# A change to a kernel

A Trainium2 kernel in raw Bass. Each change is traced through the code before it is run; then its result is given, and at the end why.

## The inputs

The reference program's inputs, by name, type and shape:

~~~text
L0_attn_hidden_states: float32 [8, 512, 128]
L0_attn_Wq: float32 [128, 128]
L0_attn_bq: float32 [128]
L0_attn_Wk: float32 [128, 128]
L0_attn_bk: float32 [128]
L0_attn_Wv: float32 [128, 128]
L0_attn_bv: float32 [128]
L0_attn_Wo: float32 [384, 128]
L0_attn_bo: float32 [128]
L0_attn_Wg: float32 [128, 3]
L0_attn_bg: float32 [3]
L0_attn_Wc: float32 [512, 128]
L0_attn_bc: float32 [128]
L0_attn_Ws: float32 [128, 1]
L0_attn_bs: float32 [1]
L0_ffn_Wq: float32 [1024, 128]
L0_ffn_keys: float32 [8, 32, 2, 64]
L0_ffn_W_down: float32 [8192, 128]
L0_ffn_W_up: float32 [8192, 128]
~~~

## The kernel

This version passes the check below. Parts that the changes do not touch are left out, as marked.

~~~python
from contextlib import ExitStack
import concourse.bass as bass
from concourse import mybir
from concourse.alu_op_type import AluOpType as ALU
F32 = mybir.dt.float32
BF16 = mybir.dt.bfloat16
ACT = mybir.ActivationFunctionType
AX_X = mybir.AxisListType.X
P = 128
RATIO = 4
SELECT_K = 64
WINDOW = 32
STEP_W = WINDOW // 2
N_HEADS = 16
COMP, SEL, WIN = range(3)
HEADS = 8
# ... lines 17 to 21 left out
PAIRS = [(5, 0), (6, 0), (7, 0), (0, 7), (0, 6), (0, 5), (0, 4), (0, 3), (0, 2), (0, 1), (2, 0),
# ... lines 23 to 26 left out
CANDS = len(PAIRS)
THIRDS = CANDS - 1 - 2 * SLOTS
TWO = 2 * CANDS
# ... lines 30 to 39 left out
    for at, (i, j) in enumerate(PAIRS):
# ... lines 41 to 54 left out
def program(nc, x, wq, bq, wk, bk, wv, bv, wo, bo, wg, bg, wc, bc, ws, bs,
            ffn_wq, ffn_keys, ffn_down, ffn_up, out):
    B, L, D = x.shape
    assert D == P and L % P == 0 and B % 2 == 0
    TB = L // P
    TILES = B * TB
    BLOCKS = L // RATIO
    WPT = P // WINDOW
    WKEYS = STEP_W * (WPT - 1) + WINDOW
    WTOK = STEP_W * WPT * (TB - 1) + WKEYS
    CS = BLOCKS + SELECT_K
    LAST = 2
    SCALE = float((D // N_HEADS) ** -0.5)
# ... lines 68 to 70 left out
    with ctx:
# ... lines 72 to 75 left out
        def sem(name):
            return ctx.enter_context(nc.semaphore(name))
# ... lines 78 to 81 left out
        c_bank = bank("c_bank")
        f_bank = bank("f_bank")
        t_bank = bank("t_bank")
# ... lines 85 to 95 left out
        bq_sb, bqs_sb, bk_sb, bv_sb, bc_sb = (sb(n, [P, 1]) for n in ("bq_sb", "bqs_sb", "bk_sb", "bv_sb", "bc_sb"))
# ... lines 97 to 109 left out
        order = sb("order", [P, HEADS, CANDS], BF16)
# ... lines 111 to 113 left out
        x_sb = sb("x_sb", [P, TILES, D])
# ... lines 115 to 119 left out
        geluT = sb("geluT", [TWO, TILES * P])
# ... lines 121 to 136 left out
        kw, vw = (sb(n, [P, WTOK]) for n in ("kw", "vw"))
        xsel = sb("xsel", [SELECT_K, D])
        csT = sb("csT", [P, CS])
        qcs, kcs, vcs = (sb(n, [P, CS]) for n in ("qcs", "kcs", "vcs"))
# ... lines 141 to 153 left out
        s_norm = [sb(f"s_norm{i}", [P, TB, D]) for i in range(2)]
        top = [sb(f"top{i}", [P, VECS, TOPK]) for i in range(2)]
        rest = sb("rest", [P, VECS, KEYS])
        topT = sb("topT", [P, 2 * P])
        gap = [sb(f"gap{i}", [P, HEADS, CANDS]) for i in range(3)]
        slot_gap = sb("slot_gap", [P, HEADS, SLOTS])
        last8 = [sb(f"last8_{i}", [P, HEADS, 8]) for i in range(2)]
        past = sb("past", [P, HEADS, CANDS])
        side = sb("side", [P, HEADS, CANDS], BF16)
        key = sb("key", [P, HEADS, CANDS], BF16)
# ... lines 164 to 167 left out
        drop = sb("drop", [P, HEADS, CANDS])
        den = [sb(f"den{i}", [P, HEADS]) for i in range(2)]
        rden = [sb(f"rden{i}", [P, HEADS]) for i in range(2)]
        prob = [sb(f"prob{i}", [P, HEADS, CANDS]) for i in range(2)]
        wgt = [sb(f"wgt{i}", [P, HEADS, CANDS]) for i in range(2)]
        c_sb = sb("c_sb", [TWO, L])
        actT = sb("actT", [TWO, L])
        tanh_f = sb("tanh_f", [P, TB, D])
        tanh1_f = sb("tanh1_f", [P, TB, D])
        half_f = sb("half_f", [P, TB, D])
        y1 = sb("y1", [P, TB, D])
        y3 = sb("y3", [P, TB, D])
        y_sb = sb("y_sb", [P, TB, D])
# ... lines 181 to 186 left out
        keysT_ready, keysT_out, fold_ready, sim_w_done, expert_of_done, experts_ready, experts_in = (
            sem(n) for n in ("keysT_ready", "keysT_out", "fold_ready", "sim_w_done", "expert_of_done", "experts_ready",
                             "experts_in"))
        gaps_step, gaps_of_done = sem("gaps_step"), sem("gaps_of_done")
        stats1, mean1, norm1_ready, xn_done = (
            sem("stats1"), sem("mean1"), sem("norm1_ready"), [sem("xn_done_even"), sem("xn_done_odd")])
        pool_step = sem("pool_step")
        xt_full, xt_out, side_full, side_out = (sem(n) for n in ("xt_full", "xt_out", "side_full", "side_out"))
        zw_done, z_ready, z_done, gate_ready = (sem(n) for n in ("zw_done", "z_ready", "z_done", "gate_ready"))
        unit_full, unit_out = sem("unit_full"), sem("unit_out")
        sim_ready, sim_top8, sim_used, top_done = sem("sim_ready"), sem("sim_top8"), sem("sim_used"), sem("top_done")
        topT_ready, topT_out, gap_ready, gap_out = (sem(n) for n in ("topT_ready", "topT_out", "gap_ready", "gap_out"))
        slot_gap_done, last8_done, past_done, side_done = (
            sem(n) for n in ("slot_gap_done", "last8_done", "past_done", "side_done"))
        key_done, slot_key_done, key8_done, over_done = (
# ... lines 202 to 209 stand in the diff
            sem(n) for n in ("sel_step", "rank_out", "rankT_ready", "rankT_out", "pick_done"))
        gate_exp, gate_step, gate_sig, gate_inv = (sem(n) for n in ("gate_exp", "gate_step", "gate_sig", "gate_inv"))
        s_ready, max_done, p_exp, rinv_done, rgate_done, p_scaled = (
            sem(n) for n in ("s_ready", "max_done", "p_exp", "rinv_done", "rgate_done", "p_scaled"))
        out_ready, sums2, mean2, squares2, norm2_step, norm2_ready, s_done = (
            sem(n) for n in ("out_ready", "sums2", "mean2", "squares2", "norm2_step", "norm2_ready", "s_done"))
        y_step, y_free, y_done, y_stored = sem("y_step"), sem("y_free"), sem("y_done"), sem("y_stored")
# ... lines 217 to 227 left out
        out_v = out.rearrange("b (t p) d -> p (b t) d", p=P)
# ... lines 229 to 233 left out
        WINDOWS = stage(0, 1, 5)
        SELECTED = stage(1, 3, 6)
        SCORED = stage(1, 3, 6)
        VALUES = stage(2, 3, 6)
        EXPS = stage(2, 4, 7)
        OUT = stage(3, 5, 8)
        MOMENTS = stage(4, 5, 8)
# ... lines 241 to 243 left out
        def _(sp):
# ... lines 245 to 253 left out
            for dst, src in ((wq_sb, wq), (wk_sb, wk), (wv_sb, wv)):
                sp.dma_start(dst[:, :], src[:, :]).then_inc(w_late, 16)
            for dst, src in ((bq_sb, bq), (bk_sb, bk), (bv_sb, bv), (bc_sb, bc)):
                sp.dma_start(dst[:, :], src.rearrange("(n a) -> n a", a=1)).then_inc(w_late, 16)
            sp.dma_start(wc_sb[:, :, :], wc.rearrange("(r p) n -> p r n", p=P)).then_inc(w_late, 16)
            sp.dma_start(wo_sb[:, :, :], wo.rearrange("(r p) n -> p r n", p=P)).then_inc(w_late, 16)
            for j in range(TB):
                sp.dma_start(vww[WKEYS:WKEYS + 1, j, :], bo.rearrange("(a n) -> a n", a=1)).then_inc(w_late, 16)
            sp.wait_ge(consts, CONSTS)
            sp.dma_start(pT_win[WKEYS:WKEYS + 1, :, :], ones_row[:, :].rearrange("a (t p) -> a t p", t=TB)
                         ).then_inc(w_late, 16)
            def store_y(b):
# ... lines 266 to 275 stand in the diff
            sp.dma_start(out_v[:, TILES - LAST:TILES, :], y_sb[:, TB - LAST:TB, :]).then_inc(y_stored, 16)
            sp.wait_ge(y_stored, 16 * (B + 1))
        @block.gpsimd
        def _(pool):
            steps = [0]
            def step(ins):
# ... lines 282 to 303 left out
            for g, (b0, b1) in enumerate(NORM_GROUPS):
# ... lines 305 to 314 left out
                for b in range(b0, b1):
                    if b in POOL_NORMS:
                        for t in range(TB * b, TB * b + TB):
                            last = nc.gpsimd.tensor_scalar(xn_all[:, t, :], x_sb[:, t, :], rstd1[:, t:t + 1],
                                                           nmr1[:, t:t + 1], ALU.mult, ALU.add)
                        last.then_inc(xn_done[b % 2], 1)
            def past_of(n):
                pool.wait_ge(last8_done, n + 1)
                if n >= 1:
                    pool.wait_ge(side_done, n)
# ... lines 325 to 330 stand in the diff
                    pool.wait_ge(out_by_done, n)
                nc.gpsimd.tensor_tensor(over[:, :, :], key[:, :, :],
                                        key8[:, :, 7:8].to_broadcast([P, HEADS, CANDS]),
# ... lines 334 to 340 stand in the diff
            def weigh(n):
                d = n % 2
                pool.wait_ge(rden_done, n + 1)
                if n >= 2:
                    pool.wait_ge(c_ready, n - 1)
                nc.gpsimd.tensor_tensor(wgt[d][:, :, :], prob[d][:, :, :],
                                        rden[d][:, :].unsqueeze(2).to_broadcast([P, HEADS, CANDS]),
                                        ALU.mult).then_inc(wgt_done, 1)
# ... lines 349 to 385 left out
            def norm2(b):
                pool.wait_ge(squares2, b + 1)
                nc.gpsimd.tensor_scalar(var2[:, :], sq2[:, :], 1.0 / D, 4e-6, ALU.mult, ALU.add).then_inc(norm2_step, 1)
                pool.wait_ge(norm2_step, 2 * b + 1)
                nc.gpsimd.tensor_tensor(rstd2[:, :], var2[:, :], neg_half[:, 0:TB], ALU.pow).then_inc(norm2_step, 1)
                pool.wait_ge(norm2_step, 2 * b + 2)
                nc.gpsimd.tensor_tensor(nmr2[:, :], nmean2[:, :], rstd2[:, :], ALU.mult).then_inc(norm2_ready, 1)
            def gate_silu(b):
                pool.wait_ge(f_out, b + 1)
                if b >= 1:
                    pool.wait_ge(y_step, 2 * b)
                nc.gpsimd.tensor_tensor(y1[:, :, :], tanh1_f[:, :, :], half_f[:, :, :], ALU.mult).then_inc(y_step, 1)
            def gate_attention(b):
                pool.wait_ge(y_step, 2 * b + 1)
                pool.wait_ge(s_done, b + 1)
                if b >= 1:
                    pool.wait_ge(y_done, b)
                nc.gpsimd.tensor_tensor(y3[:, :, :], y1[:, :, :], s_norm[b % 2][:, :, :],
                                        ALU.mult).then_inc(y_step, 1)
            def add_input(b):
                pool.wait_ge(y_step, 2 * b + 2)
                pool.wait_ge(y_free, b + 1)
                nc.gpsimd.tensor_tensor(y_sb[:, :, :], y3[:, :, :], x_sb[:, bass.ts(b, TB), :],
# ... lines 409 to 420 stand in the diff
                if n >= 1:
                    past_of(n - 1)
# ... lines 423 to 425 left out
                    normalise_gates()
                if n in MOMENTS:
# ... lines 428 to 447 stand in the diff
            for half in range(2):
                act.dma_start(fwq_sb[half * DKEY:(half + 1) * DKEY, :, :],
                              ffn_wq[bass.ts(half, HEADS * DKEY), :].rearrange("(h c) d -> c h d", h=HEADS)
# ... lines 451 to 464 left out
            for b in range(B):
                act.wait_ge(xt_full, b + 1)
                nc.scalar.activation(xT_all[:, bass.ts(b, L)], scratch[b % 2][:, :], ACT.Copy).then_inc(xt_out, 1)
                if b == 0:
                    act.wait_ge(consts, 1)
                    act.wait_ge(zw_in, 16 * ZW_DMAS)
                    for r in range(B):
                        last = nc.scalar.activation(zw_rows[:, r, :, r], zw_sb[:, :], ACT.Copy)
# ... lines 473 to 485 stand in the diff
                                     ACT.Gelu).then_inc(side_out, 1)
            act.wait_ge(w_late, 16 * LATE_DMAS)
            nc.scalar.activation(bqs_sb[:, :], bq_sb[:, :], ACT.Copy, scale=SCALE).then_inc(bqs_done, 1)
            act.wait_ge(bqs_done, 1)
            act.wait_ge(gate_ready, 1)
# ... lines 491 to 505 stand in the diff
                    act.wait_ge(key_done, n)
                nc.scalar.activation(side[:, :, :], past[:, :, :], ACT.Sign).then_inc(side_done, 1)
            def out_by_of(n):
                act.wait_ge(over_done, n + 1)
                if n >= 1:
                    act.wait_ge(drop_done, n)
                nc.scalar.activation(out_by[:, :, :], over[:, :, :], ACT.Relu, scale=OUT_SCALE).then_inc(out_by_done, 1)
            def exps(n):
                d = n % 2
                act.wait_ge(drop_done, n + 1)
                if n >= 2:
                    act.wait_ge(wgt_done, n - 1)
                    act.wait_ge(rden_done, n - 1)
                for h in range(HEADS):
# ... lines 520 to 525 stand in the diff
                    src = scratch[k % 2][0:dst.shape[0], cols:cols + dst.shape[1]]
                    if bias is None:
                        last = nc.scalar.activation(dst, src, ACT.Copy)
                    else:
                        last = nc.scalar.activation(dst, src, ACT.Identity, bias=bias[:, 0:1], scale=scale)
                last.then_inc(unit_out, 1)
            def row_sums(b):
                act.wait_ge(out_ready, b + 1)
                for j in range(TB):
                    last = nc.scalar.activation(spare[:, 0, j, :], out_bank[:, bass.ts(j, D)], ACT.Identity,
                                                accum_out=sum2[:, j:j + 1])
                last.then_inc(sums2, 1)
            def row_squares(b):
                act.wait_ge(sums2, b + 1)
                nc.scalar.activation(nmean2[:, :], sum2[:, :], ACT.Copy, scale=-1.0 / D).then_inc(mean2, 1)
                act.wait_ge(mean2, b + 1)
                for j in range(TB):
                    last = nc.scalar.activation(spare[:, 1, j, :], out_bank[:, bass.ts(j, D)], ACT.Square,
                                                bias=nmean2[:, j:j + 1], accum_out=sq2[:, j:j + 1])
                last.then_inc(squares2, 1)
            def norm_attention(b):
# ... lines 547 to 552 left out
                last.then_inc(s_done, 1)
            def weights_out(b):
                act.wait_ge(c_ready, TB * b + TB)
                if b >= 1:
                    act.wait_ge(act_done, b)
                nc.scalar.activation(c_sb[:, :], c_bank[0:TWO, :], ACT.Copy).then_inc(c_out, 1)
            def silu_parts(b):
                act.wait_ge(f_ready, b + 1)
                if b >= 1:
# ... lines 562 to 584 stand in the diff
            def attention_exps(b):
                act.wait_ge(max_done, b + 1)
                for g in range(TB):
                    nc.scalar.activation(p_win[:, g, :], s_bank[:, bass.ts(g, WKEYS)], ACT.Exp,
# ... lines 589 to 591 left out
                nc.scalar.activation(p_cs[0:SELECT_K, BLOCKS:CS],
                                     s_bank[0:SELECT_K, TB * WKEYS + BLOCKS:TB * WKEYS + CS], ACT.Exp,
                                     bias=nmax[0:SELECT_K, TB + 1:TB + 2],
                                     accum_out=rsum[0:SELECT_K, TB + 1:TB + 2]).then_inc(p_exp, 1)
            def take_probs(b):
# ... lines 597 to 664 stand in the diff
            def stats_of(src, st, mv, counter, before, done):
                for j in range(TB):
# ... lines 667 to 710 left out
            def invert_sums(n):
                d = n % 2
                dve.wait_ge(den_done, n + 1)
                if n >= 2:
                    dve.wait_ge(wgt_done, n - 1)
                nc.vector.reciprocal(rden[d][:, :], den[d][:, :]).then_inc(rden_done, 1)
# ... lines 717 to 725 left out
            def strike_8(n, q):
# ... lines 727 to 737 left out
            def next_8(n, h):
                dve.wait_ge(sim_used, 2 * n + 1 + h)
                for v in range(h * HALF_V, (h + 1) * HALF_V):
                    last = nc.vector.max(top[n % 2][:, v, 8:16], rest[:, v, :])
                last.then_inc(top_done, 1)
            def gaps_of_pairs(n):
                dve.wait_ge(gap_out, n + 1)
                if n >= 1:
                    dve.wait_ge(last8_done, n)
                first = t_bank[:, 0:HEADS * CANDS].rearrange("p (h c) -> p h c", c=CANDS)[:, :, 0:SLOTS]
                nc.vector.tensor_tensor(slot_gap[:, :, :], first, gap[n % 3][:, :, SLOTS:2 * SLOTS],
                                        ALU.min).then_inc(slot_gap_done, 1)
            def gaps_of_thirds(n):
                dve.wait_ge(slot_gap_done, 2 * n + 1)
                nc.vector.tensor_tensor(slot_gap[:, :, 0:THIRDS], slot_gap[:, :, 0:THIRDS],
                                        gap[n % 3][:, :, 2 * SLOTS:CANDS - 1], ALU.min).then_inc(slot_gap_done, 1)
            def last_gaps(n):
                dve.wait_ge(slot_gap_done, 2 * n + 2)
                if n >= 2:
                    dve.wait_ge(past_done, n - 1)
# ... lines 758 to 771 stand in the diff
                                        ALU.min).then_inc(slot_key_done, 1)
            def keys_of_thirds(n):
                dve.wait_ge(slot_key_done, 2 * n + 1)
                nc.vector.tensor_tensor(slot_key[:, :, 0:THIRDS], slot_key[:, :, 0:THIRDS],
# ... lines 776 to 781 stand in the diff
            def chain(n_done, ins):
                ins.then_inc(sel_step, 1)
                dve.wait_ge(sel_step, n_done)
            def select_tokens(n):
                d = n % 2
                dve.wait_ge(sim_ready, n + 1)
                dve.wait_ge(topT_ready, n - 1)
# ... lines 789 to 792 left out
                for r in range(SELECT_K // 8):
# ... lines 794 to 798 left out
                    last = nc.vector.max(top[d][:, 2 * r + 1, 0:8], sim_bank[d][:, bass.ts(2 * r + 1, KEYS)])
                    if 2 * (r + 1) % HALF_V == 0:
                        last.then_inc(sim_top8, 1)
# ... lines 802 to 812 stand in the diff
                nc.vector.reciprocal(gsig[:, :, :], gexp1[:, :, :]).then_inc(gate_sig, 1)
            def invert_gate_sums():
                dve.wait_ge(gate_step, 4)
                nc.vector.reciprocal(gnorm[:, :], gsum[:, :]).then_inc(gate_inv, 1)
# ... lines 817 to 820 left out
            def inverse_row_sums(b):
                dve.wait_ge(p_exp, b + 1)
                nc.vector.reciprocal(rinv[:, :], rsum[:, :]).then_inc(rinv_done, 1)
# ... lines 824 to 826 left out
            def maxima(b):
# ... lines 828 to 832 left out
                nc.vector.tensor_reduce(nmax[0:SELECT_K, TB + 1:TB + 2],
                                        s_bank[0:SELECT_K, TB * WKEYS + BLOCKS:TB * WKEYS + CS], AX_X, ALU.max,
                                        negate=True).then_inc(max_done, 1)
            def turn(n):
# ... lines 837 to 870 stand in the diff
                    invert_gate_sums()
                if b >= 1 and j == 0:
                    pick_matrix(b)
                if n in EXPS:
# ... lines 875 to 902 stand in the diff
            dve.wait_ge(key8_done, n + 1)
# ... lines 904 to 941 stand in the diff
            last_finish(1, 2)
        @block.tensor
        def _(pe):
# ... lines 945 to 978 left out
            def scores(n):
                pe.wait_ge(xt_out, n // TB + 1)
                if n >= 2:
                    pe.wait_ge(sim_used, 2 * n - 2)
                mm(sim_bank[n % 2][:, :], xT_all[:, bass.ts(n, P)], sim_w[:, :],
                   start=True, stop=True).then_inc(sim_ready, 1)
            def top_columns(n):
                pe.wait_ge(top_done, 2 * n + 2)
                if n >= 1:
                    pe.wait_ge(slot_gap_done, 2 * n - 1)
                for k in range(2):
                    last = nc.tensor.transpose(
                        t_bank[:, bass.ts(k, P)],
                        top[n % 2][:, bass.ts(k, HALF_V), :].rearrange("p v r -> p (v r)"), ident[:, :])
                last.then_inc(topT_ready, 1)
            def pair_gaps(n):
                pe.wait_ge(topT_out, n + 1)
                for k in range(2):
                    last = mm(t_bank[:, bass.ts(k, HALF_H * CANDS)], topT[:, bass.ts(k, P)],
                              gaps_of[:, :, :].rearrange("p h c -> p (h c)"), start=True, stop=True)
                last.then_inc(gap_ready, 1)
# ... lines 1000 to 1032 left out
            def project_selected(b):
# ... lines 1034 to 1072 left out
            def attention_out(b):
# ... lines 1074 to 1089 left out
                        mm(o, pT_cs[0:SELECT_K, 1, :], vwc[0:SELECT_K, 1, :], start=False, stop=False)
                    last = mm(o, pT_win[:, j, :], vww[:, j, :], start=False, stop=True)
# ... lines 1092 to 1098 stand in the diff
                    pair_gaps(n - 1)
                if n in OUT:
                    attention_out(OUT[n])
                if n in WINDOWS:
                    project_windows(WINDOWS[n])
                if n == 1:
                    pe.wait_ge(rank_out, 1)
# ... lines 1106 to 1115 stand in the diff
                    values_out(VALUES[n])
                if b >= 1 and j == 3:
# ... lines 1118 to 1126 left out
            for b in range(B):
                last = logits(b)
                if b == 0:
                    scores(1)
# ... lines 1131 to 1136 stand in the diff
                mm(c_bank[:, 0:TWO], down_sb[:, k, :], expert_of[:, k, :], start=(k == 0), stop=(k == 1))
            for k in range(2):
                mm(c_bank[:, P:P + CANDS], part_id[:, k, :], expert_of[:, k, 0:CANDS], start=(k == 0), stop=(k == 1))
            for k in range(2):
# ... lines 1141 to 1148 stand in the diff
                    for t in range(TB):
                        last = nc.tensor.transpose(z_bank[:, bass.ts(t, 4 * B)], z_sb[:, bass.ts(t, P)],
# ... lines 1151 to 1182 left out
~~~

## The check

Each version is built for the chip and then run in the instruction-level simulator with its race detector on. The run must end, and the outputs must be finite and agree with the reference within bounds. A version can fail by a data race, a semaphore race, a deadlock, NaN or inf, wrong values, a read of memory that it has not written, or a refusal by the build. The simulator fills memory that was never written with NaN and refuses most reads of bytes that still belong to an earlier tile.

## Change 1, to the kernel above

~~~diff
--- before.py
+++ after.py
@@ -202,8 +202,10 @@
             sem(n) for n in ("key_done", "slot_key_done", "key8_done", "over_done"))
         out_by_done, drop_done, den_done, rden_done = (
             sem(n) for n in ("out_by_done", "drop_done", "den_done", "rden_done"))
-        last_kept, last_prob, last_wgt, last_act, last_step, last_done = (
-            sem(n) for n in ("last_kept", "last_prob", "last_wgt", "last_act", "last_step", "last_done"))
+        last_past, last_key, last_kept, last_prob, last_den, last_wgt, last_act = (
+            sem(n) for n in ("last_past", "last_key", "last_kept", "last_prob", "last_den", "last_wgt", "last_act"))
+        late_step, late_done, last_step, last_done = (
+            sem(n) for n in ("late_step", "late_done", "last_step", "last_done"))
         wgt_done, c_ready, c_out = (sem(n) for n in ("wgt_done", "c_ready", "c_out"))
         act_done, f_ready, tanh_done, f_out = sem("act_done"), sem("f_ready"), sem("tanh_done"), sem("f_out")
         sel_step, rank_out, rankT_ready, rankT_out, pick_done = (
@@ -266,10 +268,14 @@
                 sp.wait_ge(y_done, b + 1)
                 sp.dma_start(out_v[:, bass.ts(b, TB), :], y_sb[:, :, :]).then_inc(y_stored, 16)
             sp.sem_inc(y_free, 1)
-            for b in range(B - 1):
+            for b in range(B - 2):
                 store_y(b)
                 sp.wait_ge(y_stored, 16 * (b + 1))
                 sp.sem_inc(y_free, 1)
+            sp.wait_ge(late_done, 1)
+            sp.dma_start(out_v[:, bass.ts(B - 2, TB), :], y_sb[:, :, :]).then_inc(y_stored, 16)
+            sp.wait_ge(y_stored, 16 * (B - 1))
+            sp.sem_inc(y_free, 1)
             sp.wait_ge(last_done, 1)
             sp.dma_start(out_v[:, TILES - TB:TILES - LAST, :], y_sb[:, 0:TB - LAST, :]).then_inc(y_stored, 16)
             sp.wait_ge(last_done, 2)
@@ -325,6 +331,13 @@
                 nc.gpsimd.tensor_tensor(past[:, :, :], gap[n % 3][:, :, :],
                                         last8[n % 2][:, :, 7:8].to_broadcast([P, HEADS, CANDS]),
                                         ALU.subtract).then_inc(past_done, 1)
+            def keys_of(n):
+                pool.wait_ge(side_done, n + 1)
+                pool.wait_ge(experts_in, 1)
+                if n >= 1:
+                    pool.wait_ge(over_done, n)
+                    pool.wait_ge(slot_key_done, 2 * n)
+                nc.gpsimd.tensor_tensor(key[:, :, :], side[:, :, :], order[:, :, :], ALU.add).then_inc(key_done, 1)
             def over_of(n):
                 pool.wait_ge(key8_done, n + 1)
                 if n >= 1:
@@ -334,7 +347,9 @@
                                         ALU.subtract).then_inc(over_done, 1)
             def drop_of(n):
                 pool.wait_ge(out_by_done, n + 1)
-                if n >= 1:
+                if n == TILES - 2:
+                    pool.wait_ge(last_prob, 1)
+                elif n >= 1:
                     pool.wait_ge(den_done, n)
                 nc.gpsimd.tensor_tensor(drop[:, :, :], gap[n % 3][:, :, :], out_by[:, :, :],
                                         ALU.add).then_inc(drop_done, 1)
@@ -409,12 +424,16 @@
                                         ALU.add).then_inc(y_done, 1)
             def turn(n):
                 b, j = divmod(n, TB)
-                if n >= 3:
-                    weigh(n - 3)
+                if n >= 2:
+                    keys_of(n - 2)
                 if b >= 1 and j == 3:
                     gelu_times_weights(b - 1)
                 if b >= 2 and j == 2:
-                    gate_attention(b - 2)
+                    gate_silu(b - 2)
+                if b >= 3 and j == 0:
+                    add_input(b - 3)
+                if n >= 3:
+                    weigh(n - 3)
                 if n >= 2:
                     over_of(n - 2)
                     drop_of(n - 2)
@@ -428,20 +447,17 @@
                     norm2(MOMENTS[n])
                 if n in EXPS:
                     scale_probs(EXPS[n])
-                if b >= 2 and j == 1:
-                    gate_silu(b - 2)
                 if b >= 2 and j == 3:
-                    add_input(b - 2)
+                    gate_attention(b - 2)
             for n in range(TILES):
                 turn(n)
+            add_input(B - 3)
+            keys_of(TILES - 2)
+            norm2(B - 1)
+            over_of(TILES - 2)
             weigh(TILES - 3)
-            gate_silu(B - 2)
-            over_of(TILES - 2)
-            gate_attention(B - 2)
             drop_of(TILES - 2)
-            norm2(B - 1)
             weigh(TILES - 2)
-            add_input(B - 2)
         @block.scalar
         def _(act):
             act.dma_start(keys_sb[:, :, :], ffn_keys.rearrange("(t h) k s c -> (h k) t (s c)", t=2)).then_inc(keys_in, 16)
@@ -473,13 +489,24 @@
                     last.then_inc(zw_done, 1)
                 if b + 2 in ACT_NORMS:
                     norm_rows(b + 2)
+            def take_topT(n):
+                act.wait_ge(topT_ready, n + 1)
+                nc.scalar.activation(topT[:, :], t_bank[:, 0:2 * P], ACT.Copy).then_inc(topT_out, 1)
+            def take_gaps(n):
+                act.wait_ge(gap_ready, n + 1)
+                if n >= 3:
+                    act.wait_ge(drop_done, n - 2)
+                nc.scalar.activation(gap[n % 3][:, :, :].rearrange("p h c -> p (h c)"), t_bank[:, 0:HEADS * CANDS],
+                                     ACT.Copy).then_inc(gap_out, 1)
             act.wait_ge(z_ready, 1)
             nc.scalar.activation(z_sb[:, :], z_bank[0:4 * B, :], ACT.Identity, bias=bz_sb[:, 0:1]).then_inc(z_done, 1)
+            take_topT(0)
             act.wait_ge(experts_ready, 1)
             nc.scalar.activation(downT[:, :], c_bank[:, 0:TWO], ACT.Copy)
             nc.scalar.activation(order[:, :, :], c_bank[:, P:P + CANDS].unsqueeze(1).to_broadcast([P, HEADS, CANDS]),
                                  ACT.Copy, scale=1.0 / (TOPK * TOPK))
             nc.scalar.activation(up_sb[:, :], c_bank[0:TWO, 2 * P:3 * P], ACT.Copy).then_inc(experts_in, 1)
+            take_gaps(0)
             for b in range(B):
                 act.wait_ge(side_full, b + 1)
                 nc.scalar.activation(geluT[:, bass.ts(b, L)], side_bank[b % 2][0:TWO, :],
@@ -491,15 +518,6 @@
             nc.scalar.activation(gexp[:, :, :, :],
                                  z_bank[:, 0:4 * TILES].rearrange("p (t g b) -> p g t b", g=4, b=B)[:, 1:4, :, :],
                                  ACT.Exp, scale=-1.0).then_inc(gate_exp, 1)
-            def take_topT(n):
-                act.wait_ge(topT_ready, n + 1)
-                nc.scalar.activation(topT[:, :], t_bank[:, 0:2 * P], ACT.Copy).then_inc(topT_out, 1)
-            def take_gaps(n):
-                act.wait_ge(gap_ready, n + 1)
-                if n >= 3:
-                    act.wait_ge(drop_done, n - 2)
-                nc.scalar.activation(gap[n % 3][:, :, :].rearrange("p h c -> p (h c)"), t_bank[:, 0:HEADS * CANDS],
-                                     ACT.Copy).then_inc(gap_out, 1)
             def side_of(n):
                 act.wait_ge(past_done, n + 1)
                 if n >= 1:
@@ -520,6 +538,13 @@
                     last = nc.scalar.activation(prob[d][:, h, :], drop[:, h, :], ACT.Exp, scale=-1.0,
                                                 accum_out=den[d][:, h:h + 1])
                 last.then_inc(den_done, 1)
+            def last_exps(n):
+                if n < TILES - 1:
+                    act.wait_ge(drop_done, n + 1)
+                else:
+                    act.wait_ge(last_kept, 2)
+                act.wait_ge(wgt_done, n - 1)
+                nc.scalar.activation(prob[n % 2][:, :, :], drop[:, :, :], ACT.Exp, scale=-1.0).then_inc(last_prob, 1)
             def unit(b, k, outs):
                 act.wait_ge(unit_full, m_unit(b, k) + 1)
                 for dst, cols, bias, scale in outs:
@@ -562,23 +587,28 @@
                     act.wait_ge(y_step, 2 * b - 1)
                 f_v = f_bank[:, :].rearrange("p (t d) -> p t d", t=TB)
                 nc.scalar.activation(tanh_f[:, :, :], f_v, ACT.Tanh, scale=0.5).then_inc(tanh_done, 1)
-                nc.scalar.activation(half_f[:, :, :], f_v, ACT.Copy, scale=0.5)
+                half = nc.scalar.activation(half_f[:, :, :], f_v, ACT.Copy, scale=0.5)
+                if b == B - 2:
+                    half.then_inc(f_out, 1)
+                    return
                 act.wait_ge(tanh_done, b + 1)
                 nc.scalar.activation(tanh1_f[:, :, :], tanh_f[:, :, :], ACT.Identity, bias=1.0).then_inc(f_out, 1)
             def last_silu(k):
                 act.wait_ge(f_ready, B + k)
                 t = slice(LAST * k, LAST * k + LAST)
                 if k == 0:
-                    act.wait_ge(y_step, 2 * B - 3)
+                    act.wait_ge(late_step, 1)
                 f_v = (last_f if k else f_bank)[:, :].rearrange("p (t d) -> p t d", t=TB)[:, t, :]
                 nc.scalar.activation(tanh_f[:, t, :], f_v, ACT.Tanh, scale=0.5)
                 nc.scalar.activation(half_f[:, t, :], f_v, ACT.Copy, scale=0.5).then_inc(f_out, 1)
-            def take_queries(b):
+            def take_windows(b):
                 act.wait_ge(unit_full, m_unit(b, U_QW) + 1)
                 overlap = bass.AP(scratch[U_QW % 2], 0, [[512, P], [STEP_W, L // WINDOW], [1, WINDOW]])
                 nc.scalar.activation(qw[:, :].rearrange("p (w t) -> p w t", t=WINDOW), overlap, ACT.Identity,
                                      bias=bqs_sb[:, 0:1], scale=SCALE).then_inc(unit_out, 1)
                 unit(b, U_KW, [(kw[:, :], 0, bk_sb, 1.0)])
+                unit(b, U_VW, [(vw[:, :], 0, bv_sb, 1.0)])
+                unit(b, U_COMP, [(csT[:, 0:BLOCKS], 0, bc_sb, 1.0)])
             def take_values(b):
                 unit(b, U_VWW, [(vww[0:WKEYS, :, :].rearrange("p t d -> p (t d)"), 0, None, 1.0)])
                 unit(b, U_VWC, [(vwc[:, :, :].rearrange("p t d -> p (t d)"), 0, None, 1.0)])
@@ -597,68 +627,67 @@
                 unit(b, U_PTW, [(pT_win[0:WKEYS, :, :].rearrange("p t q -> p (t q)"), 0, None, 1.0)])
                 unit(b, U_PTC, [(pT_cs[:, 0, :], 0, None, 1.0),
                                 (pT_cs[0:SELECT_K, 1, 0:SELECT_K], P, None, 1.0)])
-            def take_selected(b):
-                unit(b, U_SEL, [(xsel[:, :], 0, None, 1.0)])
-                unit(b, U_SELT, [(csT[:, BLOCKS:CS], 0, None, 1.0)])
-                unit(b, U_QK, [(qcs[:, :], 0, bqs_sb, SCALE), (kcs[:, :], CS, bk_sb, 1.0)])
             def turn(n):
                 b, j = divmod(n, TB)
-                if n >= 1:
+                if n >= 2:
                     take_topT(n - 1)
+                if b >= 1 and j == 3:
+                    weights_out(b - 1)
+                if n >= 3:
+                    side_of(n - 2)
+                if n >= 2:
+                    take_gaps(n - 1)
+                if n in SELECTED:
+                    unit(SELECTED[n], U_SEL, [(xsel[:, :], 0, None, 1.0)])
+                if n >= 3:
+                    exps(n - 3)
+                if n in SELECTED:
+                    unit(SELECTED[n], U_SELT, [(csT[:, BLOCKS:CS], 0, None, 1.0)])
                 if n in OUT:
                     take_probs(OUT[n])
                 if n in NORMED:
                     norm_attention(NORMED[n])
-                if b >= 1 and j == 3:
-                    weights_out(b - 1)
+                if n in MOMENTS and n not in OUT:
+                    row_sums(MOMENTS[n])
+                if n in EXPS:
+                    attention_exps(EXPS[n])
+                if n >= 2:
+                    out_by_of(n - 2)
+                if n in SELECTED:
+                    unit(SELECTED[n], U_QK, [(qcs[:, :], 0, bqs_sb, SCALE), (kcs[:, :], CS, bk_sb, 1.0)])
+                    unit(SELECTED[n], U_V, [(vcs[:, :], 0, bv_sb, 1.0)])
+                if n in VALUES:
+                    take_values(VALUES[n])
                 if n in MOMENTS:
-                    row_sums(MOMENTS[n])
-                if n in VALUES and n not in SELECTED:
-                    take_values(VALUES[n])
-                if n >= 1:
-                    take_gaps(n - 1)
-                if n in MOMENTS:
+                    if n in OUT:
+                        row_sums(MOMENTS[n])
                     row_squares(MOMENTS[n])
                 if n in WINDOWS:
-                    take_queries(WINDOWS[n])
-                if n in SELECTED:
-                    take_selected(SELECTED[n])
-                if n in EXPS:
-                    attention_exps(EXPS[n])
-                if n >= 2:
-                    out_by_of(n - 2)
-                if n in WINDOWS:
-                    unit(WINDOWS[n], U_VW, [(vw[:, :], 0, bv_sb, 1.0)])
-                    unit(WINDOWS[n], U_COMP, [(csT[:, 0:BLOCKS], 0, bc_sb, 1.0)])
-                if n in SELECTED:
-                    unit(SELECTED[n], U_V, [(vcs[:, :], 0, bv_sb, 1.0)])
-                if n in VALUES and n in SELECTED:
-                    take_values(VALUES[n])
+                    take_windows(WINDOWS[n])
                 if b >= 2 and j == 1:
                     silu_parts(b - 2)
-                if n >= 2:
-                    exps(n - 2)
-                if n >= 1:
-                    side_of(n - 1)
                 if n == 1:
+                    side_of(0)
                     act.wait_ge(rankT_ready, 1)
                     nc.scalar.activation(rankT[:, :, :], f_bank[:, 0:TILES].rearrange("p (t b) -> p t b", b=B),
                                          ACT.Copy).then_inc(rankT_out, 1)
             for n in range(TILES):
                 turn(n)
+            row_sums(B - 1)
             take_topT(TILES - 1)
-            row_sums(B - 1)
+            side_of(TILES - 2)
             take_gaps(TILES - 1)
+            row_squares(B - 1)
+            last_exps(TILES - 3)
+            act.wait_ge(last_past, 1)
+            act.wait_ge(key_done, TILES - 1)
+            nc.scalar.activation(side[:, :, :], past[:, :, :], ACT.Sign).then_inc(last_past, 1)
             silu_parts(B - 2)
             out_by_of(TILES - 2)
-            row_squares(B - 1)
-            side_of(TILES - 1)
-            exps(TILES - 2)
             norm_attention(B - 1)
+            last_exps(TILES - 2)
+            last_exps(TILES - 1)
             last_silu(0)
-            act.wait_ge(last_kept, 2)
-            act.wait_ge(wgt_done, TILES - 2)
-            nc.scalar.activation(prob[1][:, :, :], drop[:, :, :], ACT.Exp, scale=-1.0).then_inc(last_prob, 1)
             last_silu(1)
         @block.vector
         def _(dve):
@@ -758,14 +787,11 @@
                 for h in range(HEADS):
                     last = nc.vector.max(last8[n % 2][:, h, :], slot_gap[:, h, :])
                 last.then_inc(last8_done, 1)
-            def keys_of(n):
-                dve.wait_ge(side_done, n + 1)
-                dve.wait_ge(experts_in, 1)
-                if n >= 1:
-                    dve.wait_ge(over_done, n)
-                nc.vector.tensor_tensor(key[:, :, :], side[:, :, :], order[:, :, :], ALU.add).then_inc(key_done, 1)
             def keys_of_pairs(n):
-                dve.wait_ge(key_done, n + 1)
+                if n < TILES - 1:
+                    dve.wait_ge(key_done, n + 1)
+                else:
+                    dve.wait_ge(last_key, 1)
                 if n >= 1:
                     dve.wait_ge(key8_done, n)
                 nc.vector.tensor_tensor(slot_key[:, :, :], key[:, :, 0:SLOTS], key[:, :, SLOTS:2 * SLOTS],
@@ -776,6 +802,8 @@
                                         key[:, :, 2 * SLOTS:CANDS - 1], ALU.min).then_inc(slot_key_done, 1)
             def last_keys(n):
                 dve.wait_ge(slot_key_done, 2 * n + 2)
+                if n >= 1:
+                    dve.wait_ge(over_done, n)
                 for h in range(HEADS):
                     last = nc.vector.max(key8[:, h, :], slot_key[:, h, :])
                 last.then_inc(key8_done, 1)
@@ -802,11 +830,13 @@
                     k += 2
                     dve.wait_ge(sel_step, k)
                     src, dst = dst, (sel_b if dst is sel_a else sel_a)
+                gaps_of_pairs(0)
                 k += 1
                 chain(k, nc.vector.tensor_scalar(sel_mask[:, :], src[:, :], NO_SCORE, None, ALU.is_equal))
                 k += 1
                 chain(k, nc.vector.tensor_tensor_scan(sel_cnt[:, :], sel_mask[:, :], zero_row[0:B, :], 0.0,
                                                       ALU.add, ALU.add))
+                gaps_of_thirds(0)
                 nc.vector.tensor_tensor(sel_rank[:, :], sel_cnt[:, :], sel_mask[:, :], ALU.mult).then_inc(rank_out, 1)
             def invert_gates():
                 dve.wait_ge(gate_step, 1)
@@ -837,34 +867,33 @@
                 b, j = divmod(n, TB)
                 if n != 2:
                     first_8(n)
+                strike_8(n, 0)
+                strike_8(n, 1)
+                if n >= 2:
+                    keys_of_pairs(n - 2)
                 if n in EXPS:
                     maxima(EXPS[n])
-                if n >= 3:
-                    invert_sums(n - 3)
-                if n >= 2:
-                    keys_of(n - 2)
-                strike_8(n, 0)
-                if n >= 2:
-                    keys_of_pairs(n - 2)
-                strike_8(n, 1)
-                if n >= 2:
-                    keys_of_thirds(n - 2)
                 if n == 2:
                     first_pick()
                 strike_8(n, 2)
                 if n >= 2:
+                    keys_of_thirds(n - 2)
+                strike_8(n, 3)
+                if n >= 2:
                     last_keys(n - 2)
-                if n >= 1:
+                if n >= 3:
+                    invert_sums(n - 3)
+                if n >= 2:
                     gaps_of_pairs(n - 1)
-                strike_8(n, 3)
-                if n >= 1:
+                next_8(n, 0)
+                if n >= 2:
                     gaps_of_thirds(n - 1)
-                next_8(n, 0)
-                if n >= 1:
+                next_8(n, 1)
+                if n >= 2:
                     last_gaps(n - 1)
-                next_8(n, 1)
                 if n == 1:
                     select_tokens(2)
+                    last_gaps(0)
                 if n == 2:
                     invert_gates()
                 if n == 3:
@@ -875,28 +904,62 @@
                     inverse_row_sums(EXPS[n])
             for n in range(TILES):
                 turn(n)
-            invert_sums(TILES - 3)
-            keys_of(TILES - 2)
-            keys_of_pairs(TILES - 2)
-            keys_of_thirds(TILES - 2)
-            last_keys(TILES - 2)
-            gaps_of_pairs(TILES - 1)
-            gaps_of_thirds(TILES - 1)
-            last_gaps(TILES - 1)
             n, d, b = TILES - 1, (TILES - 1) % 2, B - 1
+            def last_sums(m):
+                dve.wait_ge(last_prob, m - (TILES - 3) + 1)
+                if m >= 2:
+                    dve.wait_ge(rden_done, m - 1)
+                nc.vector.tensor_reduce(den[m % 2][:, :], prob[m % 2][:, :, :], AX_X, ALU.add).then_inc(last_den, 1)
+                dve.wait_ge(last_den, m - (TILES - 3) + 1)
+                dve.wait_ge(wgt_done, m - 1)
+                nc.vector.reciprocal(rden[m % 2][:, :], den[m % 2][:, :]).then_inc(rden_done, 1)
+            def last_gelu(k, source, at, signal):
+                tiles = slice((LAST * k) * P, (LAST * k + LAST) * P)
+                nc.vector.tensor_tensor(actT[:, tiles], geluT[:, bass.ds(b * L + LAST * k * P, LAST * P)],
+                                        source[0:TWO, at:at + LAST * P], ALU.mult).then_inc(signal, 1)
+            def late_finish():
+                dve.wait_ge(f_out, B - 1)
+                dve.wait_ge(y_step, 2 * (B - 2))
+                nc.vector.scalar_tensor_tensor(y1[:, :, :], tanh_f[:, :, :], 1.0, half_f[:, :, :],
+                                               ALU.add, ALU.mult).then_inc(late_step, 1)
+                dve.wait_ge(late_step, 1)
+                dve.wait_ge(s_done, B - 1)
+                dve.wait_ge(y_done, B - 2)
+                nc.vector.tensor_tensor(y3[:, :, :], y1[:, :, :], s_norm[(B - 2) % 2][:, :, :],
+                                        ALU.mult).then_inc(late_step, 1)
+                dve.wait_ge(late_step, 2)
+                dve.wait_ge(y_free, B - 1)
+                nc.vector.tensor_tensor(y_sb[:, :, :], y3[:, :, :], x_sb[:, bass.ts(B - 2, TB), :],
+                                        ALU.add).then_inc(late_done, 1)
+            def last_finish(k, step):
+                t = slice(LAST * k, LAST * k + LAST)
+                dve.wait_ge(f_out, B + k)
+                dve.wait_ge(late_done, 1)
+                nc.vector.scalar_tensor_tensor(y1[:, t, :], tanh_f[:, t, :], 1.0, half_f[:, t, :],
+                                               ALU.add, ALU.mult).then_inc(last_step, 1)
+                dve.wait_ge(last_step, step + 1)
+                dve.wait_ge(s_done, b + 1)
+                nc.vector.tensor_tensor(y3[:, t, :], y1[:, t, :], s_norm[b % 2][:, t, :], ALU.mult).then_inc(last_step, 1)
+                dve.wait_ge(last_step, step + 2)
+                dve.wait_ge(y_free, B)
+                nc.vector.tensor_tensor(y_sb[:, t, :], y3[:, t, :],
+                                        x_sb[:, TB * b + LAST * k:TB * b + LAST * (k + 1), :],
+                                        ALU.add).then_inc(last_done, 1)
+            gaps_of_pairs(n)
+            gaps_of_thirds(n)
+            last_gaps(n)
             dve.wait_ge(last8_done, n + 1)
             dve.wait_ge(side_done, n)
             nc.vector.tensor_tensor(past[:, :, :], gap[n % 3][:, :, :],
                                     last8[d][:, :, 7:8].to_broadcast([P, HEADS, CANDS]),
-                                    ALU.subtract).then_inc(past_done, 1)
-            def last_gelu(k, source, at, signal):
-                tiles = slice((LAST * k) * P, (LAST * k + LAST) * P)
-                nc.vector.tensor_tensor(actT[:, tiles], geluT[:, bass.ds(b * L + LAST * k * P, LAST * P)],
-                                        source[0:TWO, at:at + LAST * P], ALU.mult).then_inc(signal, 1)
-            dve.wait_ge(c_ready, TILES - LAST)
-            dve.wait_ge(f_ready, B - 1)
-            last_gelu(0, c_bank, 0, act_done)
-            keys_of(n)
+                                    ALU.subtract).then_inc(last_past, 1)
+            keys_of_pairs(n - 1)
+            keys_of_thirds(n - 1)
+            last_keys(n - 1)
+            last_sums(n - 2)
+            dve.wait_ge(last_past, 2)
+            dve.wait_ge(over_done, n)
+            nc.vector.tensor_tensor(key[:, :, :], side[:, :, :], order[:, :, :], ALU.add).then_inc(last_key, 1)
             keys_of_pairs(n)
             keys_of_thirds(n)
             last_keys(n)
@@ -904,38 +967,23 @@
             dve.wait_ge(out_by_done, n)
             nc.vector.tensor_tensor(over[:, :, :], key[:, :, :], key8[:, :, 7:8].to_broadcast([P, HEADS, CANDS]),
                                     ALU.is_gt).then_inc(last_kept, 1)
-            invert_sums(n - 1)
             dve.wait_ge(last_kept, 1)
-            dve.wait_ge(den_done, n)
+            dve.wait_ge(last_prob, 2)
             nc.vector.scalar_tensor_tensor(drop[:, :, :].rearrange("p h c -> p (h c)"),
                                            over[:, :, :].rearrange("p h c -> p (h c)"), OUT_SCALE,
                                            gap[n % 3][:, :, :].rearrange("p h c -> p (h c)"),
                                            ALU.mult, ALU.add).then_inc(last_kept, 1)
-            def last_finish(k, step):
-                t = slice(LAST * k, LAST * k + LAST)
-                dve.wait_ge(f_out, B + k)
-                if k == 0:
-                    dve.wait_ge(y_step, 2 * B - 2)
-                nc.vector.scalar_tensor_tensor(y1[:, t, :], tanh_f[:, t, :], 1.0, half_f[:, t, :],
-                                               ALU.add, ALU.mult).then_inc(last_step, 1)
-                dve.wait_ge(last_step, step + 1)
-                dve.wait_ge(s_done, b + 1)
-                if k == 0:
-                    dve.wait_ge(y_done, B - 1)
-                nc.vector.tensor_tensor(y3[:, t, :], y1[:, t, :], s_norm[b % 2][:, t, :], ALU.mult).then_inc(last_step, 1)
-                dve.wait_ge(last_step, step + 2)
-                dve.wait_ge(y_free, B)
-                nc.vector.tensor_tensor(y_sb[:, t, :], y3[:, t, :],
-                                        x_sb[:, TB * b + LAST * k:TB * b + LAST * (k + 1), :],
-                                        ALU.add).then_inc(last_done, 1)
-            dve.wait_ge(last_prob, 1)
-            nc.vector.tensor_reduce(den[d][:, :], prob[d][:, :, :], AX_X, ALU.add).then_inc(den_done, 1)
-            invert_sums(n)
+            last_sums(n - 1)
+            dve.wait_ge(c_ready, TILES - LAST)
+            dve.wait_ge(f_ready, B - 1)
+            last_gelu(0, c_bank, 0, act_done)
+            last_sums(n)
             dve.wait_ge(rden_done, n + 1)
             dve.wait_ge(c_ready, n - 1)
             nc.vector.tensor_tensor(wgt[d][:, :, :], prob[d][:, :, :],
                                     rden[d][:, :].unsqueeze(2).to_broadcast([P, HEADS, CANDS]),
                                     ALU.mult).then_inc(last_wgt, 1)
+            late_finish()
             last_finish(0, 0)
             dve.wait_ge(c_ready, TILES)
             last_gelu(1, last_c, 0, last_act)
@@ -1092,7 +1140,7 @@
                 last.then_inc(out_ready, 1)
             def turn(n):
                 b, j = divmod(n, TB)
-                if n >= 1:
+                if n >= 2:
                     top_columns(n - 1)
                     if n + 1 < TILES:
                         scores(n + 1)
@@ -1106,10 +1154,10 @@
                     for t in range(TB):
                         last = nc.tensor.transpose(f_bank[:, bass.ts(t, B)], sel_rank[:, bass.ts(t, P)], ident[0:B, 0:B])
                     last.then_inc(rankT_ready, 1)
+                if n in SELECTED:
+                    project_selected(SELECTED[n])
                 if n >= 3:
                     expert_weights(n - 3)
-                if n in SELECTED:
-                    project_selected(SELECTED[n])
                 if n in SCORED:
                     attention_scores(SCORED[n])
                 if n in VALUES:
@@ -1131,6 +1179,8 @@
                 if b + 2 < B:
                     transpose_rows(b + 2)
             last.then_inc(z_ready, 1)
+            scores(2)
+            top_columns(0)
             pe.wait_ge(down_in, 16 * DOWN_DMAS)
             pe.wait_ge(expert_of_done, 1)
             for k in range(2):
@@ -1141,8 +1191,9 @@
                 last = mm(c_bank[0:TWO, 2 * P:3 * P], expert_of[:, k, :], wup_sb[:, k, :],
                           start=(k == 0), stop=(k == 1))
             last.then_inc(experts_ready, 1)
+            pe.wait_ge(gaps_of_done, 1)
+            pair_gaps(0)
             pe.wait_ge(experts_in, 1)
-            pe.wait_ge(gaps_of_done, 1)
             for b in range(B):
                 if b == 1:
                     pe.wait_ge(z_done, 1)
~~~

### Trace

1. Hunks in order.
 - Semaphores: adds `last_past`, `last_key`, `last_den`, `late_step`, `late_done`.
 - SP: batch B-2 is stored on `late_done`.
 - Pool: gains `keys_of` (`key`, `side`, `order`); `drop_of` has a new wait for TILES-2; `turn` and the tail are reordered.
 - ACT: `take_topT(0)`/`take_gaps(0)` move into the preamble; `last_exps` added; `silu_parts(B-2)` stops after `half_f`; units reordered in `turn`; new tail.
 - DVE: `keys_of` removed, a wait added in `last_keys`, tile 0's gaps go inside `select_tokens`, `turn` reordered, tail with `last_sums` and `late_finish`.
 - PE: `scores(2)`, `top_columns(0)`, `pair_gaps(0)` move before the loop; `project_selected` moves ahead of `expert_weights`.
 Below T = TILES.

2. Does every `key` writer have its guards? Pool's `keys_of(n)` waits `side_done` n+1, `over_done` n and `slot_key_done` 2n. Readers of the previous key are pairs and thirds (DVE, 2 increments a tile) and `over_of` (Pool). At n=0 only side and order are needed; at n=5 the waits are 6, 5, 10; at T-2 they are T-1, T-2, 2T-4. All readers are covered. The last key is written by DVE after `last_past` 2 and `over_done` T-1, and `keys_of_pairs(T-1)` waits `last_key` 1. The removed DVE wait on `over_done` protected `key8` too; the new line in `last_keys`, `dve.wait_ge(over_done, n)`, restores that. Operands are SBUF only, so Pool may use them.

3. Steady cycle at turn n. Pool opens with `keys_of(n-2)`, needing `side_of(n-2)`, which ACT runs in turn n after `take_topT(n-1)` and `weights_out`. That needs `past_of(n-2)` in Pool turn n-1, which needs `last_gaps(n-2)` in DVE turn n-1. `take_topT` needs `top_done` 2n, from DVE turn n-1. `exps(n-3)` needs `drop_of(n-3)` in Pool turn n-1. `weigh(n-3)` needs `invert_sums(n-3)` in DVE turn n, which needs `exps(n-3)`; ACT issues that before `out_by_of(n-2)`. `over_of(n-2)` needs `last_keys(n-2)`, issued by DVE before `invert_sums`. No back edge appears.

4. Unit order: could ACT wait for `U_SEL` while PE waits for `take_probs`? PE issues attention_out, windows, selected; ACT takes SEL, SELT, probs, QK, V, values, windows. A turn in both SELECTED and OUT, or SELECTED and WINDOWS, would stop both. The body of `stage` is left out. One reading fits the printed tail: first argument = offset from 4b in the steady state, the others = absolute turns of batches 0 and 1. That gives WINDOWS 1, 5, 8, 12; SELECTED 3, 6, 9, 13; OUT 5, 8, 11, 15; MOMENTS 5, 8, 12, with B-1 falling at T, which matches `row_sums(B-1)` after the loop. No clash then. OUT and MOMENTS meet at 5 and 8, where the new code runs `row_sums` after `take_probs`; windows come last, as PE issues them after attention_out. At turn 10 `attention_exps` precedes `take_values`; its `max_done` depends on turn 9 scores. This rests on an inferred schedule.

5. Start-up. PE runs `scores(2)` (waits `sim_used` 2, from DVE turn 0) and `top_columns(0)` (`top_done` 2, also turn 0). ACT takes topT after `z_done`, then the experts, then `take_gaps(0)`. `pair_gaps(0)` waits `gaps_of_done` and `topT_out` 1. DVE turn 1 enters `select_tokens(2)`: `sim_ready` 3 and `topT_ready` 1 are both met without PE's loop. Inside, `gaps_of_pairs(0)` waits `gap_out` 1; the producers need nothing from `rank_out`. `last_gaps(0)` gives `last8_done` 1, Pool turn 1 makes past, ACT turn 1 makes side after windows(0). PE turn 1 waits `rank_out` only after `project_windows`. No cycle. In PE `turn`, `pair_gaps(n - 1)` has the indentation of the `if n >= 2:` body, so tile 0 is not repeated.

6. Does something overwrite `t_bank` between `pair_gaps(0)` and DVE's read? `top_columns(1)` waits `slot_gap_done` 1, which follows that read, and the read follows `gap_out`, so ACT and DVE do not meet in the bank. The binding of `side_bank` is left out; an alias there would be a race, but no printed line shows one.

7. DVE neighbours: are strikes 0 and 1, now adjacent, safe? The body of `strike_8` is left out. In the old turn 1, `first_8`, strike 0 and strike 1 were already adjacent, since the steps between needed n≥2 or EXPS; in old turn 0 strikes 2, 3 and both `next_8` halves were adjacent too. The same function carries the same waits.

8. Tail of the chain. `den_done` ends at T-3 (`exps(T-4)`); `drop_of(T-3)` waits exactly that. `last_exps(T-3)`: `drop_done` T-2, gives `last_prob` 1, the wait of `drop_of(T-2)`. `last_exps(T-2)`: `drop_done` T-1, gives 2, the wait before DVE rewrites `drop`. `last_exps(T-1)`: `last_kept` 2. Buffer prob[1] is read by `last_sums(T-3)` and `weigh(T-3)`; the overwrite waits `wgt_done` T-2, and that weigh itself waits on the later `rden_done`. In `last_sums(m)`, den is free at `rden_done` m-1 and rden at `wgt_done` m-1: T-4, T-3, T-2 for the three tiles, all reached.

9. Tail deadlock walk. ACT: row sums, topT, `side_of(T-2)`, gaps, squares, `last_exps(T-3)`, then `last_past` 1. DVE: gaps of T-1, `past` after `side_done` T-1, giving `last_past` 1. Pool: `keys_of(T-2)`, `norm2(B-1)` (squares already issued ahead), `over_of(T-2)` from DVE `last_keys(T-2)`, `weigh(T-3)` from `last_sums(T-3)`, `drop_of(T-2)`. DVE waits `last_past` 2 (ACT's Sign, after `key_done` T-1) and `over_done` T-1. ACT `silu_parts(B-2)` needs `f_ready` B-1, from Pool's gelu in turn T-1. Everything advances. `last_past` has two incrementers, but ACT's follows its own wait for 1, so the values are unambiguous.

10. Batch B-2's finish. `y_step` ends at 2(B-2), `y_done` at B-2, as `late_finish` waits. SP's `y_free` is 1+(B-2)=B-1, then B; `y_stored` is 16(B-1), then 16(B+1) with the two last stores. `f_out` B-1 comes from the `half_f` activation; is `tanh_f` complete too? Its write precedes on ACT, whose queue the Trainium skill calls strict FIFO; the increment is on the later engine instruction, the pattern `last_silu` also relies on. ACT rewrites `tanh_f` only after `late_step` 1; `last_finish` waits `late_done` 1 before y1, and `y_free` B before y_sb. The value is (tanh+1)·half, the same product.

11. `last_gelu(0)` comes after `last_sums(T-2)`: `c_ready` T-2 needs `weigh(T-3)`, already released by `last_sums(T-3)`. `last_sums(T)`-style overrun does not occur; the highest `last_prob` wait is 3 and three increments exist.

12. Nothing printed fails. The riskiest access is DVE's early read of `t_bank` for tile 0, closed by `gap_out` 1 and PE's `slot_gap_done` wait, with the unseen `side_bank` as residue. Second is the inferred stage schedule. The forecast is a pass.

Verdict before the run: it passes the check (chance of passing: 77 in 100).

### Result

The version passed the check.

## Why change 1 passed

A near version deadlocked:

~~~text
DeadlockException: Deadlock detected!
simulate(): machine quiescent with 7 timeline(s) still parked — deadlock:
  Core 0: PL is stuck at I-910 (TensorTensor, kernel.py:352): den_done (Sem154) is 29 and must be >= 30. Everything found on this core that adds to it has run; ACT I-2091 (Activation, kernel.py:536) is the last in program order.
  Core 0: PE is stuck at I-6524 (EventSemaphore, just before kernel.py:1067): act_done (Sem170) is 7 and must be >= 8. DVE I-5341 (TensorTensor, kernel.py:916) would add 1, but comes 6 instructions after I-5332, where DVE is stuck.
[cut]
~~~

From that version to this one:

~~~diff
--- before.py
+++ after.py
@@ -348,5 +348,7 @@
             def drop_of(n):
                 pool.wait_ge(out_by_done, n + 1)
-                if n >= 1:
+                if n == TILES - 2:
+                    pool.wait_ge(last_prob, 1)
+                elif n >= 1:
                     pool.wait_ge(den_done, n)
                 nc.gpsimd.tensor_tensor(drop[:, :, :], gap[n % 3][:, :, :], out_by[:, :, :],
~~~

The place where the near version breaks is the end of Pool's chain. After the change, `exps(n - 3)` runs only inside ACT's `turn`, so `den_done` ends at TILES-3. The last three tiles go through `last_exps`, which increments `last_prob` instead.

`drop_of(TILES - 2)` must still wait until the previous tile's exponentials have read `drop`. The line that keeps this right is `if n == TILES - 2: pool.wait_ge(last_prob, 1)`. `last_exps(TILES - 3)` gives that first increment once it has read `drop`, and its own waits are `drop_done` TILES-2 and `wgt_done` TILES-4, both of which Pool has already produced by the end of its last `turn`. Later, DVE rewrites `drop` after `dve.wait_ge(last_prob, 2)`.

The near version kept `if n >= 1: pool.wait_ge(den_done, n)` for this tile too. Its message says `den_done` is 29 and must be >= 30, with every adder found on the core already run. Hence TILES-2 is 30 and TILES is 32: tiles 0 to 28 give 29 increments.

PE's wait for `act_done` 8 is downstream, since DVE is stuck before the instruction that adds it; DVE likely waits for a later `last_prob` (that part is cut). The deciding rule, from the message and the code, is that a semaphore wait above all its increments never ends. The simulator's pass settles nothing about the chip.

The trace in hindsight. The forecast was right. Step 8 decided it: it counted `den_done` to TILES-3, matched that with `drop_of(TILES-3)`, and gave `last_prob` 1 to `drop_of(TILES-2)`. With TILES 32 the count is 29, the value in the near version's message. Step 9 walked the rest of the tail.



Step 4 rested on an inferred body of `stage`, step 6 on the unseen binding of `side_bank`, and step 7 on the unseen body of `strike_8`. Step 5's `sim_used` 2 from DVE turn 0, and step 11's link from `weigh(TILES-3)` to `c_ready`, also depend on lines left out. The pass settles that none of these made this version fail the check; it does not confirm the guessed schedule itself.

To carry over. When the last tiles of a loop move to a special path that signals a new semaphore, count the final value of the old one and check every remaining wait on it, including those on other engines. A wait that guarded a buffer must give way to an order behind the new reader, such as a wait for its signal.
